# A change to a kernel

A Trainium2 kernel in Tile for eight cores. Each change is traced through the code before it is run; then its result is given, and at the end why.

## The inputs

From the reference program:

~~~python
kernel_name = 'mk_xattn_ffn_d1_seqx_r4_959b85'
~~~

The reference program's inputs, by name, type and shape, before any split over the cores:

~~~text
x: bfloat16 [4, 512, 256]
ctx_512: bfloat16 [4, 1024, 128]
L0_xattn_Wk: bfloat16 [256, 256]
L0_xattn_bk: bfloat16 [256]
L0_xattn_Wq: bfloat16 [256, 256]
L0_xattn_bq: bfloat16 [256]
L0_xattn_Wv: bfloat16 [256, 256]
L0_xattn_bv: bfloat16 [256]
L0_xattn_Wck: bfloat16 [128, 256]
L0_xattn_bck: bfloat16 [256]
L0_xattn_Wcq: bfloat16 [256, 256]
L0_xattn_bcq: bfloat16 [256]
L0_xattn_Wcv: bfloat16 [128, 256]
L0_xattn_bcv: bfloat16 [256]
L0_xattn_Wp: bfloat16 [256, 256]
L0_xattn_bp: bfloat16 [256]
L0_ffn_router_scale: bfloat16 [256]
L0_ffn_router_w: bfloat16 [256, 8]
L0_ffn_gating_w: bfloat16 [8, 2, 512, 256]
L0_ffn_linear_w: bfloat16 [8, 512, 256]
L0_ffn_per_expert_scale: bfloat16 [8]
~~~

## The kernel

This version passes the check below.

~~~python
from concourse import bass, mybir
from concourse.kernels.custom_comms.mesh import tile_mesh_allgather_device
from concourse.kernels.custom_comms.operand import get_peer_info
from concourse.libnrt import PhysicalAddress
F32 = mybir.dt.float32
BF = mybir.dt.bfloat16
HF = mybir.dt.float16
U32 = mybir.dt.uint32
AF = mybir.ActivationFunctionType
ALU = mybir.AluOpType
AX = mybir.AxisListType
GROUPS = [list(range(8))]
SHIFT_SELF = 2.0
SHIFT_CROSS = 6.0
def input_shard_spec():
    return {
        "x": (("core_a", "core_b"), None, None),
        "ctx_512": (("core_a", "core_b"), None, None),
        "L0_ffn_gating_w": (("core_a", "core_b", "hbm"), None, None, None),
    }
def peers_of(arm):
    chip = [PhysicalAddress(arm.pa.node_id, arm.pa.rid, pnc) for pnc in range(8)]
    pas = sorted(chip, key=lambda pa: pa.to_logical())
    rank = [pa.pnc for pa in pas].index(arm.pa.pnc)
    return rank, pas
def bc(ap, dim, n):
    if not isinstance(ap, bass.AP):
        ap = ap[:]
    ap = ap.unsqueeze(dim)
    sh = list(ap.shape)
    sh[dim] = n
    return ap.broadcast_to(sh)
def kernel(tc, ins, outs):
    nc = tc.nc
    out = outs[0]
    PE, V, S, G = nc.tensor, nc.vector, nc.scalar, nc.gpsimd
    pid = nc.partition_id()
    r = pid % 2
    L = lambda n: ins["L0_xattn_" + n]
    FW = lambda n: ins["L0_ffn_" + n]
    with (
        tc.sbuf_pool(name="c", bufs=1) as c,
        tc.sbuf_pool(name="p", bufs=4) as pp,
        tc.psum_pool(name="ps", bufs=2) as psp,
        tc.psum_pool(name="pa", bufs=2) as pap,
        tc.psum_pool(name="pm", bufs=2) as pmp,
        tc.manual_schedule(engines={mybir.EngineType.PE, mybir.EngineType.Activation, mybir.EngineType.Pool}),
    ):
        def slot(dt=F32):
            return psp.tile([128, 2, 512 if dt == F32 else 1024], dt, name="s" + str(dt)[-2:], tag="s")
        def misc(dt=F32):
            return pmp.tile([128, 512 if dt == F32 else 1024], dt, name="m" + str(dt)[-2:], tag="m")
        x_sb = c.tile([128, 4, 256], BF, name="x_sb")
        xv = ins["x"][0].rearrange("(t p) d -> p t d", p=128)
        ctx_sb = c.tile([128, 8, 128], BF, name="ctx_sb")
        W = {}
        for nm in ("Wk", "Wq", "Wcq", "Wck", "Wv", "Wcv", "Wp"):
            W[nm] = c.tile([128, L(nm).shape[0] // 128, 256], BF, name=nm)
        vecs = c.tile([16, 128], BF, name="vecs")
        def ldw(eng, nm):
            eng.dma_start(out=W[nm][:], in_=L(nm).rearrange("(k p) n -> p k n", p=128))
        def ldv(eng, i, t):
            eng.dma_start(out=vecs[2 * i:2 * i + 2, :], in_=t.rearrange("(k p) -> k p", p=128))
        nc.sync.dma_start(out=x_sb[:, 0:2], in_=xv[:, 0:2])
        nc.scalar.dma_start(out=x_sb[:, 2:4], in_=xv[:, 2:4])
        ldw(nc.sync, "Wq")
        nc.scalar.dma_start(out=ctx_sb[:], in_=ins["ctx_512"][0].rearrange("(p t) d -> p t d", p=128))
        ldv(nc.sync, 0, L("bq"))
        ldw(nc.scalar, "Wk")
        ldv(nc.sync, 1, L("bk"))
        ldv(nc.sync, 2, L("bcq"))
        ldv(nc.sync, 3, L("bck"))
        ldw(nc.sync, "Wck")
        ldw(nc.sync, "Wcq")
        ldw(nc.sync, "Wv")
        bvb = c.tile([128, 2, 256], BF, name="bvb")
        nc.sync.dma_start(out=bvb[:, 0], in_=bc(L("bv"), 0, 128))
        ldw(nc.sync, "Wcv")
        nc.sync.dma_start(out=bvb[:, 1], in_=bc(L("bcv"), 0, 128))
        ldv(nc.sync, 4, FW("router_scale"))
        gw = c.tile([128, 8, 256], BF, name="gw")
        nc.sync.dma_start(out=gw[:], in_=FW("gating_w")[0].rearrange("g (b p) d -> p (g b) d", p=128))
        ldw(nc.sync, "Wp")
        xo = c.tile([128, 2, 256], BF, name="xo")
        xov = ins["x"][0].rearrange("(c p two) d -> two p c d", two=2, p=128)
        nc.sync.dma_start(out=xo[:], in_=xov[bass.ds(r, 1)].squeeze(0))
        bpb = c.tile([128, 256], BF, name="bpb")
        nc.sync.dma_start(out=bpb[:], in_=bc(L("bp"), 0, 128))
        pes = c.tile([128, 8], BF, name="pes")
        nc.sync.dma_start(out=pes[:], in_=bc(FW("per_expert_scale"), 0, 128))
        rw = c.tile([128, 2, 8], BF, name="rw")
        nc.sync.dma_start(out=rw[:], in_=FW("router_w").rearrange("(k p) e -> p k e", p=128))
        lw = c.tile([128, 8, 4, 256], BF, name="lw")
        for e in range(0, 8, 2):
            nc.sync.dma_start(out=lw[:, e:e + 2], in_=FW("linear_w")[e:e + 2].rearrange("e (b p) d -> p e b d", p=128))
        half = c.tile([128, 4], F32, name="half")
        G.memset(half[:], -0.5)
        def eye(dt, nm):
            t = c.tile([128, 128], dt, name=nm)
            G.memset(t[:], 1.0)
            G.affine_select(out=t[:], in_=t[:], pattern=[[-1, 128]], compare_op=ALU.is_equal, fill=0.0, base=0,
                            channel_multiplier=1)
            return t
        hmask = c.tile([128, 8], HF, name="hmask")
        G.memset(hmask[:], 1.0)
        G.affine_select(out=hmask[:], in_=hmask[:], pattern=[[-16, 8]], compare_op=ALU.is_ge, fill=0.0, base=0,
                        channel_multiplier=1)
        G.affine_select(out=hmask[:], in_=hmask[:], pattern=[[16, 8]], compare_op=ALU.is_ge, fill=0.0, base=15,
                        channel_multiplier=-1)
        identh = eye(HF, "identh")
        ident = eye(BF, "ident")
        hmf = c.tile([128, 8, 128], HF, name="hmf")
        S.copy(out=hmf[:], in_=bc(hmask[:], 2, 128))
        idf = c.tile([128, 128], F32, name="idf")
        msk = c.tile([128, 64], HF, name="msk")
        psA = [c.tile([128, 4, 256], HF, name=f"psA{i}") for i in range(4)]
        psB = [c.tile([128, 2, 512], HF, name=f"psB{i}") for i in range(4)]
        va = c.tile([128, 4, 16, 17], HF, name="va")
        vca = c.tile([128, 8, 16, 17], HF, name="vca")
        io8 = c.tile([128, 8], F32, name="io8")
        def late_consts():
            G.tensor_copy(out=idf[:], in_=ident[:])
            tri = c.tile([128, 128], F32, name="tri")
            G.memset(tri[:], 1.0)
            G.affine_select(out=tri[:], in_=tri[:], pattern=[[1, 128]], compare_op=ALU.is_ge, fill=0.0, base=0,
                            channel_multiplier=-1)
            G.tensor_copy(out=msk[:], in_=tri[:, bass.ds(r, 64, step=2)])
            G.memset(va[:, :, :, 16:17], 1.0)
            for t in psA:
                G.memset(t[:, :, 0:64], 0.0)
            G.memset(vca[:, :, :, 16:17], 1.0)
            for t in psB:
                G.memset(t[:, :, 0:64], 0.0)
            G.iota(io8[:], pattern=[[1, 8]], base=0, channel_multiplier=0, allow_small_or_imprecise_dtypes=True)
        zw = c.tile([128, 512], HF, name="zw")
        V.memset(zw[:], 0.0)
        wps = pap.tile([128, 512], F32, name="wps", tag="av")
        for _ in range(9):
            PE.matmul(wps[:], lhsT=zw[:, 0:128], rhs=zw[:], start=True, stop=True)
        def ln_stats(src_list, nm):
            n = len(src_list)
            st = c.tile([128, n, 6], F32, name=nm + "st")
            mv = c.tile([128, n, 2], F32, name=nm + "mv")
            rs = c.tile([128, n], F32, name=nm + "rs")
            ve = c.tile([128, n], F32, name=nm + "ve")
            for t in range(n):
                V.bn_stats(out=st[:, t], in_=src_list[t])
            for t in range(n):
                V.bn_aggr(out=mv[:, t], in_=st[:, t])
            V.tensor_scalar(out=ve[:], in0=mv[:, :, 1], scalar1=1e-5, scalar2=None, op0=ALU.add)
            G.tensor_tensor(out=rs[:], in0=ve[:], in1=half[:, 0:n], op=ALU.pow)
            return mv, rs
        ln1 = [ln_stats([x_sb[:, 2 * hf + t] for t in range(2)], "l1%d" % hf) for hf in range(2)]
        late_consts()
        vps = misc(BF)
        PE.transpose(vps[:, 0:8], vecs[0:8, :], ident[0:8, 0:8])
        vec = c.tile([128, 8], F32, name="vec")
        ctxT = c.tile([128, 1024], BF, name="ctxT")
        qT = {"s": c.tile([128, 2, 256], HF, name="qTs"), "c": c.tile([128, 2, 256], HF, name="qTc")}
        qz = {"s": c.tile([128, 2, 8, 256], HF, name="qzs"), "c": c.tile([128, 2, 8, 256], HF, name="qzc")}
        kT = c.tile([128, 2, 512], HF, name="kT")
        kcT = c.tile([128, 2, 1024], HF, name="kcT")
        xn = c.tile([128, 4, 256], HF, name="xn")
        xnT = c.tile([128, 2, 512], HF, name="xnT")
        V.tensor_copy(out=vec[:], in_=vps[:, 0:8])
        def norm_half(hf):
            mv, rs = ln1[hf]
            for t in range(2):
                V.tensor_scalar(out=xn[:, 2 * hf + t], in0=x_sb[:, 2 * hf + t], scalar1=mv[:, t, 0:1],
                                scalar2=rs[:, t:t + 1], op0=ALU.subtract, op1=ALU.mult)
        def xT_half(hf):
            xps = misc(HF)
            for t in range(2):
                for kc in range(2):
                    PE.transpose(xps[:, kc * 256 + t * 128:kc * 256 + t * 128 + 128],
                                 xn[:, 2 * hf + t, kc * 128:(kc + 1) * 128], identh[:])
            V.tensor_copy(out=xnT[:, :, hf * 256:hf * 256 + 256],
                          in_=xps[:, 0:512].rearrange("p (k t) -> p k t", k=2))
        def proj_q(nm, ct, ch, meng):
            b0 = 0 if nm == "s" else 4
            qp = misc()
            for kc in range(2):
                PE.matmul(qp[:, 0:128], lhsT=W["Wq" if nm == "s" else "Wcq"][:, kc, ct * 128:(ct + 1) * 128],
                          rhs=xnT[:, kc, bass.ds(r + ch * 256, 128, step=2)], start=kc == 0, stop=kc == 1)
            V.tensor_scalar(out=qT[nm][:, ct, ch * 128:ch * 128 + 128], in0=qp[:, 0:128],
                            scalar1=vec[:, b0 + ct:b0 + ct + 1], scalar2=None, op0=ALU.add)
            hn = 4 if nm == "s" and ct == 0 and ch == 0 else 8
            for h in range(0, 8, hn):
                meng.tensor_tensor(out=qz[nm][:, ct, h:h + hn, ch * 128:ch * 128 + 128],
                                   in0=bc(qT[nm][:, ct, ch * 128:ch * 128 + 128], 1, hn), in1=hmf[:, h:h + hn],
                                   op=ALU.mult)
        def proj_k(ct, hf, eng):
            kp = misc()
            for kc in range(2):
                PE.matmul(kp[:, 0:256], lhsT=W["Wk"][:, kc, ct * 128:(ct + 1) * 128],
                          rhs=xnT[:, kc, hf * 256:hf * 256 + 256], start=kc == 0, stop=kc == 1)
            o = kT[:, ct, hf * 256:hf * 256 + 256]
            if eng is V:
                V.tensor_scalar(out=o, in0=kp[:, 0:256], scalar1=vec[:, 2 + ct:3 + ct], scalar2=None, op0=ALU.add)
            else:
                S.activation(out=o, in_=kp[:, 0:256], func=AF.Identity, bias=vec[:, 2 + ct:3 + ct])
        def proj_kc(ct, hf, eng):
            kp = misc()
            PE.matmul(kp[:], lhsT=W["Wck"][:, 0, ct * 128:(ct + 1) * 128], rhs=ctxT[:, hf * 512:(hf + 1) * 512],
                      start=True, stop=True)
            o = kcT[:, ct, hf * 512:(hf + 1) * 512]
            if eng is V:
                V.tensor_scalar(out=o, in0=kp[:], scalar1=vec[:, 6 + ct:7 + ct], scalar2=None, op0=ALU.add)
            else:
                S.activation(out=o, in_=kp[:], func=AF.Identity, bias=vec[:, 6 + ct:7 + ct])
        def ev_v(dst, vp, i):
            V.tensor_tensor(out=dst, in0=vp[:].rearrange("p (t h d) -> p t h d", t=2, d=16),
                            in1=bc(bvb[:, i].rearrange("p (h d) -> p h d", d=16), 1, 2), op=ALU.add)
        def proj_v(t0):
            vp = misc()
            for t in range(2):
                for kc in range(2):
                    PE.matmul(vp[:, t * 256:(t + 1) * 256], lhsT=xnT[:, kc, (t0 + t) * 128:(t0 + t + 1) * 128],
                              rhs=W["Wv"][:, kc], start=(kc == 0 and t == 0), stop=kc == 1, skip_group_check=True)
            ev_v(va[:, t0:t0 + 2, :, 0:16], vp, 0)
        def proj_vc(t):
            vp = misc()
            for j in range(2):
                PE.matmul(vp[:, j * 256:(j + 1) * 256], lhsT=ctxT[:, (t + j) * 128:(t + j + 1) * 128],
                          rhs=W["Wcv"][:, 0], start=j == 0, stop=True, skip_group_check=True)
            ev_v(vca[:, t:t + 2, :, 0:16], vp, 1)
        cps = pap.tile([128, 1024], BF, name="cps", tag="av")
        for t in range(8):
            PE.transpose(cps[:, t * 128:(t + 1) * 128], ctx_sb[:, t], ident[:])
        S.copy(out=ctxT[:], in_=cps[:])
        norm_half(0)
        xT_half(0)
        proj_q("s", 0, 0, V)
        proj_k(0, 0, S)
        proj_kc(0, 0, S)
        proj_q("s", 1, 0, V)
        proj_k(1, 0, S)
        norm_half(1)
        def bg_front():
            proj_q("c", 0, 0, V)
            yield
            proj_kc(0, 1, S)
            yield
            proj_v(0)
            yield
            proj_vc(0)
            yield
            proj_vc(2)
            yield
            xT_half(1)
            yield
            proj_vc(4)
            yield
            proj_vc(6)
            yield
            proj_q("c", 1, 0, V)
            yield
            proj_kc(1, 0, V)
            yield
            proj_kc(1, 1, V)
            yield
        def bg_late():
            for ct in range(2):
                proj_q("s", ct, 1, G)
                yield
                proj_k(ct, 1, V)
                yield
            proj_v(2)
            yield
            for ct in range(2):
                proj_q("c", ct, 1, G)
                yield
        gmine = c.tile([128, 2048], BF, name="gmine")
        gT = c.tile([128, 8, 2048], BF, name="gT")
        res = c.tile([128, 2, 256], F32, name="res")
        rws = c.tile([128, 2, 2, 8], BF, name="rws")
        def bg_w():
            for kc in range(2):
                gp = misc(BF)
                for b in range(8):
                    PE.transpose(gp[:, b * 128:b * 128 + 128], gw[:, b, kc * 128:(kc + 1) * 128], ident[:])
                V.tensor_copy(out=gmine[:, kc * 1024:(kc + 1) * 1024], in_=gp[:])
                yield
            tile_mesh_allgather_device(tc, gT[:], gmine[:], "R p f -> S p R f", replica_groups=GROUPS)
            vps = misc(BF)
            PE.transpose(vps[:, 0:10], vecs[0:10, :], ident[0:10, 0:10])
            vecb = c.tile([128, 2], BF, name="vecb")
            V.tensor_copy(out=vecb[:], in_=vps[:, 8:10])
            rwf = c.tile([128, 2, 8], F32, name="rwf")
            V.tensor_tensor(out=rwf[:], in0=rw[:], in1=bc(vecb[:, 0:2], 2, 8), op=ALU.mult)
            V.tensor_copy(out=rws[:, :, 0], in_=rwf[:])
            V.tensor_tensor(out=rws[:, :, 1], in0=rwf[:], in1=rws[:, :, 0], op=ALU.subtract)
            for ch in range(2):
                G.tensor_tensor(out=res[:, ch], in0=xo[:, ch], in1=bpb[:], op=ALU.add)
            yield
        def score(dst, nm, kt, h, k0, q0, n):
            ct, hh = h // 8, h % 8
            PE.matmul(dst, lhsT=kt[:, ct, k0 * 128:(k0 + 1) * 128], rhs=qz[nm][:, ct, hh, q0:q0 + n], start=True,
                      stop=True, skip_group_check=True)
        class Acc:
            def __init__(self, vt):
                self.t = pap.tile([128, 16, 17], F32, name="av", tag="av")
                self.vt, self.first = vt, True
            def run(self, jobs):
                for h, P, kb in jobs:
                    PE.matmul(self.t[:, h, :], lhsT=P, rhs=self.vt[:, kb, h, :], start=self.first, stop=True,
                              skip_group_check=True)
                    self.first = False
        def do_exp(o, i, shift):
            S.activation(out=o, in_=i, func=AF.Exp, scale=0.25, bias=-shift)
        def domask(pt, n):
            dv = pt[:, :, 64:192].rearrange("p h (a b) -> p h a b", a=2)
            (G if n == 4 else V).tensor_tensor(out=dv, in0=dv, in1=bc(bc(msk[:], 1, 2), 1, n), op=ALU.mult)
        def unit_selfA(u):
            sl = slot()
            pt = psA[u % 4]
            hs = range(4 * u, 4 * u + 4)
            for i, h in enumerate(hs):
                o = (i % 2) * 192
                score(sl[:, i // 2, o:o + 64], "s", kT, h, 1, 64, 64)
                score(sl[:, i // 2, o + 64:o + 192], "s", kT, h, 0, 0, 128)
            do_exp(pt[:, :, 64:256].rearrange("p (a b) c -> p a b c", a=2),
                   sl[:, :, 0:384].rearrange("p a (b c) -> p a b c", b=2), SHIFT_SELF)
            domask(pt, 4)
            return [(h, pt[:, i, 128 * j:128 * j + 128], 1 - j) for i, h in enumerate(hs) for j in range(2)]
        def unit_selfB(u):
            sl = slot()
            pt = psB[u % 4]
            hs = range(2 * u, 2 * u + 2)
            for i, h in enumerate(hs):
                score(sl[:, i, 0:64], "s", kT, h, 3, 192, 64)
                score(sl[:, i, 64:192], "s", kT, h, 2, 128, 128)
                score(sl[:, i, 192:320], "s", kT, h, 0, 128, 128)
                score(sl[:, i, 320:448], "s", kT, h, 1, 128, 128)
            do_exp(pt[:, :, 64:512], sl[:, :, 0:448], SHIFT_SELF)
            domask(pt, 2)
            return [(h, pt[:, i, 128 * j:128 * j + 128], kb) for i, h in enumerate(hs)
                    for j, kb in enumerate((3, 2, 0, 1))]
        def unit_cross(ch, h):
            sl = slot()
            for k in range(8):
                score(sl[:, k // 4, (k % 4) * 128:(k % 4) * 128 + 128], "c", kcT, h, k, ch * 128, 128)
            pt = pp.tile([128, 2, 512], HF, name="pc")
            do_exp(pt[:], sl[:], SHIFT_CROSS)
            return [(h, pt[:, k // 4, (k % 4) * 128:(k % 4) * 128 + 128], k) for k in range(8)]
        def normalize(acc, nm):
            rc = c.tile([128, 16], F32, name="rc" + nm)
            y = c.tile([128, 16, 16], F32, name="y" + nm)
            V.reciprocal(out=rc[:], in_=acc.t[:, :, 16])
            V.tensor_tensor(out=y[:], in0=acc.t[:, :, 0:16], in1=bc(rc[:], 2, 16), op=ALU.mult)
            return y
        x2 = c.tile([128, 2, 256], F32, name="x2")
        fT = c.tile([128, 2, 256], HF, name="fT")
        fL = c.tile([128, 2, 256], HF, name="fL")
        xs = c.tile([128, 8, 2, 128], HF, name="xs")
        fin = c.tile([128, 2, 256], BF, name="fin")
        lnf, cws = {}, {}
        def post(ch, ys, yc):
            n = str(ch)
            Q0 = ch * 128
            y = c.tile([128, 256], F32, name="y" + n)
            V.tensor_tensor(out=y[:], in0=ys[:].rearrange("p a b -> p (a b)"),
                            in1=yc[:].rearrange("p a b -> p (a b)"), op=ALU.add)
            yield
            yT = c.tile([128, 2, 256], BF, name="yT" + n)
            yp = misc()
            for kc in range(2):
                PE.transpose(yp[:, kc * 128:(kc + 1) * 128], y[:, kc * 128:(kc + 1) * 128], idf[:])
            V.tensor_copy(out=yT[:, 0], in_=yp[:, 0:256])
            V.tensor_tensor(out=yT[:, 1], in0=yp[:, 0:256], in1=yT[:, 0], op=ALU.subtract)
            yield
            op = misc()
            for j in range(4):
                PE.matmul(op[:, 0:256], lhsT=yT[:, j // 2, (j % 2) * 128:(j % 2) * 128 + 128], rhs=W["Wp"][:, j % 2],
                          start=j == 0, stop=j == 3)
            V.tensor_tensor(out=x2[:, ch], in0=op[:, 0:256], in1=res[:, ch], op=ALU.add)
            mv, rs = ln_stats([x2[:, ch]], "l2" + n)
            xf = c.tile([128, 256], F32, name="xf" + n)
            V.tensor_scalar(out=xf[:], in0=x2[:, ch], scalar1=mv[:, 0, 0:1], scalar2=rs[:, 0:1], op0=ALU.subtract,
                            op1=ALU.mult)
            lnf[ch] = (mv, rs)
            yield
            fp = misc()
            for kc in range(2):
                PE.transpose(fp[:, kc * 128:kc * 128 + 128], xf[:, kc * 128:(kc + 1) * 128], idf[:])
            fpv = fp[:, 0:256].rearrange("p (a b) -> p a b", a=2)
            V.tensor_copy(out=fT[:, :, Q0:Q0 + 128], in_=fpv)
            V.tensor_tensor(out=fL[:, :, Q0:Q0 + 128], in0=fpv, in1=fT[:, :, Q0:Q0 + 128], op=ALU.subtract)
            yield
        def router(ch):
            n = str(ch)
            Q0 = ch * 128
            mv, rs = lnf[ch]
            lp = misc()
            for j in range(4):
                PE.matmul(lp[:, 0:16], lhsT=(fT, fL)[j // 2][:, j % 2, Q0:Q0 + 128],
                          rhs=rws[:, j % 2].rearrange("p a b -> p (a b)"), start=j == 0, stop=j == 3)
            ms = c.tile([128, 2], F32, name="ms" + n)
            V.tensor_tensor(out=ms[:, 0:1], in0=rs[:], in1=rs[:], op=ALU.mult)
            V.tensor_tensor(out=ms[:, 0:1], in0=ms[:, 0:1], in1=mv[:, :, 1], op=ALU.mult)
            V.tensor_scalar(out=ms[:, 0:1], in0=ms[:, 0:1], scalar1=1e-6, scalar2=None, op0=ALU.add)
            G.tensor_tensor(out=ms[:, 1:2], in0=ms[:, 0:1], in1=half[:, 0:1], op=ALU.pow)
            lg2 = c.tile([128, 2, 8], F32, name="lg2" + n)
            lg = c.tile([128, 8], F32, name="lg" + n)
            V.tensor_copy(out=lg2[:], in_=lp[:, 0:16].rearrange("p (b e) -> p b e", b=2))
            V.tensor_tensor(out=lg[:], in0=lg2[:, 0], in1=lg2[:, 1], op=ALU.add)
            mx = c.tile([128, 8], F32, name="mx" + n)
            mi = c.tile([128, 8], U32, name="mi" + n)
            mif = c.tile([128, 2], F32, name="mif" + n)
            V.max(out=mx[:], in_=lg[:])
            dd = c.tile([128, 1], F32, name="dd" + n)
            V.tensor_tensor(out=dd[:], in0=mx[:, 0:1], in1=mx[:, 1:2], op=ALU.subtract)
            V.tensor_tensor(out=dd[:], in0=dd[:], in1=ms[:, 1:2], op=ALU.mult)
            V.max_index(out=mi[:], in_max=mx[:], in_values=lg[:])
            V.tensor_copy(out=mif[:], in_=mi[:, 0:2])
            yield
            yield
            th = c.tile([128, 1], F32, name="th" + n)
            S.activation(out=th[:], in_=dd[:], func=AF.Tanh, scale=1.0 / 32.0)
            c2 = c.tile([128, 2], F32, name="c2" + n)
            V.tensor_scalar(out=c2[:, 0:1], in0=th[:], scalar1=0.5, scalar2=0.5, op0=ALU.mult, op1=ALU.add)
            V.tensor_scalar(out=c2[:, 1:2], in0=th[:], scalar1=-0.5, scalar2=0.5, op0=ALU.mult, op1=ALU.add)
            oh = c.tile([128, 2, 8], F32, name="oh" + n)
            for k in range(2):
                V.tensor_scalar(out=oh[:, k], in0=io8[:], scalar1=mif[:, k:k + 1], scalar2=c2[:, k:k + 1],
                                op0=ALU.is_equal, op1=ALU.mult)
            cwf = c.tile([128, 8], F32, name="cwf" + n)
            V.tensor_tensor(out=cwf[:], in0=oh[:, 0], in1=oh[:, 1], op=ALU.add)
            if ch == 1:
                cw = c.tile([128, 8], F32, name="cw" + n)
                V.tensor_tensor(out=cw[:], in0=cwf[:], in1=pes[:], op=ALU.mult)
                cws[ch] = cw
                yield
                return
            cw = c.tile([128, 8], BF, name="cw" + n)
            V.tensor_tensor(out=cw[:], in0=cwf[:], in1=pes[:], op=ALU.mult)
            yield
            yield
            for e0 in (0, 2, 4, 6):
                cb = misc()
                for e in range(2):
                    PE.matmul(cb[:, e * 128:e * 128 + 128], lhsT=cw[:, e0 + e:e0 + e + 1].broadcast_to([128, 128]),
                              rhs=ident[:], start=True, stop=True, skip_group_check=True)
                V.tensor_tensor(out=xs[:, e0:e0 + 2], in0=bc(fT[:, :, 0:128], 1, 2),
                                in1=bc(cb[:, 0:256].rearrange("p (e t) -> p e t", e=2), 2, 2), op=ALU.mult)
                yield
        def gate(dst, e, g, hb, ch, first):
            for kc in range(2):
                w0 = kc * 1024 + g * 512 + hb * 128
                PE.matmul(dst, lhsT=gT[:, e, w0:w0 + 128],
                          rhs=xs[:, e, kc] if (g == 1 and ch == 0) else fT[:, kc, ch * 128:(ch + 1) * 128],
                          start=(kc == 0 and first), stop=kc == 1, skip_group_check=True)
        NBG = 6
        GA = c.tile([128, NBG, 2, 4, 128], BF, name="GA")
        def gates_bg(g):
            for e in range(NBG):
                for hp in range(2):
                    gb = misc()
                    for b in range(2):
                        gate(gb[:, b * 128:(b + 1) * 128], e, g, 2 * hp + b, 0, b == 0)
                    V.tensor_copy(out=GA[:, e, g, 2 * hp:2 * hp + 2],
                                  in_=gb[:, 0:256].rearrange("p (a b) -> p a b", a=2))
                    yield
        def gates_direct(e, ch):
            gp = slot()
            for g in range(2):
                for hb in range(4):
                    gate(gp[:, g, hb * 128:(hb + 1) * 128], e, g, hb, ch, hb == 0)
            ge = pp.tile([128, 512], BF, name="ge")
            S.activation(out=ge[:], in_=gp[:, 0], func=AF.Gelu_apprx_tanh)
            a2 = pp.tile([128, 4, 128], BF, name="a2")
            V.tensor_tensor(out=a2[:].rearrange("p a b -> p (a b)"), in0=gp[:, 1], in1=ge[:], op=ALU.mult)
            return a2
        def down(dst, at, e, first, last):
            for hb in range(4):
                PE.matmul(dst, lhsT=at[:, hb], rhs=lw[:, e, hb], start=(first and hb == 0), stop=(last and hb == 3),
                          skip_group_check=True)
        def run(*gens):
            for g in gens:
                yield from g
        def step():
            next(bg[0], None)
        def postA():
            for _ in post(0, ys["s0"], ys["c0"]):
                yield
                yield
            g0, rt = gates_bg(0), router(0)
            for _ in rt:
                next(g0, None)
                next(g0, None)
                yield
            for i, _ in enumerate(run(g0, gates_bg(1))):
                if i % 2:
                    yield
        units = [("s0", lambda u=u: unit_selfA(u)) for u in range(4)]
        units += [("c0", lambda h=h: unit_cross(0, h)) for h in range(16)]
        units += [("s1", lambda u=u: unit_selfB(u)) for u in range(8)]
        units += [("c1", lambda h=h: unit_cross(1, h)) for h in range(16)]
        bg = [run(bg_front(), bg_w(), bg_late())]
        n_unit = 0
        acc, cur, ys = None, None, {}
        def retire(p):
            nonlocal acc, cur
            key, js = p
            if key != cur:
                if cur is not None:
                    ys[cur] = normalize(acc, cur)
                    if cur == "c0":
                        for _ in bg[0]:
                            pass
                        bg[0] = postA()
                acc, cur = Acc(va if key[0] == "s" else vca), key
            acc.run(js)
        fifo = []
        for key, fn in units:
            fifo.append((key, fn()))
            n_unit += 1
            for _ in range(2 if n_unit <= 2 else 1):
                step()
            if len(fifo) > 2:
                retire(fifo.pop(0))
        for p in fifo:
            retire(p)
        ys["c1"] = normalize(acc, "c1")
        for _ in bg[0]:
            pass
        pB, rB = post(1, ys["s1"], ys["c1"]), router(1)
        def hot(g):
            with tc.high_priority():
                next(g, None)
        hot(pB)
        oA = pap.tile([128, 256], F32, name="oA", tag="av")
        at = c.tile([128, NBG, 4, 128], BF, name="at")
        gel = c.tile([128, NBG, 4, 128], BF, name="gel")
        for e in range(0, NBG, 2):
            S.activation(out=gel[:, e:e + 2], in_=GA[:, e:e + 2, 0], func=AF.Gelu_apprx_tanh)
        a6 = gates_direct(6, 0)
        hot(pB)
        a7 = gates_direct(7, 0)
        hot(pB)
        for e in range(0, NBG, 2):
            V.tensor_tensor(out=at[:, e:e + 2], in0=GA[:, e:e + 2, 1], in1=gel[:, e:e + 2], op=ALU.mult)
        for e in range(NBG):
            down(oA[:], at[:, e], e, e == 0, False)
        hot(pB)
        prev = gates_direct(0, 1)
        hot(rB)
        down(oA[:], a6, 6, False, False)
        down(oA[:], a7, 7, False, True)
        V.tensor_tensor(out=fin[:, 0], in0=oA[:], in1=x2[:, 0], op=ALU.add)
        accB = x2[:, 1]
        for e in range(8):
            nxt = gates_direct(e + 1, 1) if e < 7 else None
            if e == 0:
                for _ in range(4):
                    hot(rB)
            ob = misc()
            down(ob[:, 0:256], prev, e, True, True)
            o = fin[:, 1] if e == 7 else c.tile([128, 256], F32, name=f"accB{e % 2}")[:]
            V.scalar_tensor_tensor(out=o, in0=ob[:, 0:256], scalar=cws[1][:, e:e + 1], in1=accB, op0=ALU.mult,
                                   op1=ALU.add)
            accB, prev = o, nxt
        recv = c.tile([128, 2, 8, 256], BF, name="recv")
        ov = out.rearrange("b (c p two) d -> c p b two d", two=2, p=128)
        with tc.collective(replica_groups=GROUPS, shared_outs=[recv[:]], sems=2) as cc:
            for arm in tc.SwitchCoreId([mybir.EngineType.Pool, mybir.EngineType.SP]):
                rank, pas = peers_of(arm)
                if rank:
                    info = get_peer_info(pas[rank], pas[0])
                    for ch in range(2):
                        cc.remote_dma(recv[:, ch, rank], fin[:, ch], remote_sem=cc.sems[ch], pid=info.peer_pid,
                                      routing_id=info.peer_routing_id, dma_engine_mask=info.peer_dma_mask)
                else:
                    cc.wait_entry_barrier(synchronizes=[recv[:]])
                    inc = sum(bin(get_peer_info(pas[q], pas[0]).peer_dma_mask).count("1") for q in range(1, 8))
                    for ch in range(2):
                        nc.sync.dma_start(out=ov[ch, :, 0, 0], in_=fin[:, ch])
                        cc.wait_inc(cc.sems[ch], inc, acquire=[recv[:]])
                        nc.sync.dma_start(out=ov[ch, :, 0, 1], in_=recv[:, ch, 1])
                        nc.sync.dma_start(out=ov[ch, :, 1:4],
                                          in_=recv[:, ch, 2:8].rearrange("p (b two) d -> p b two d", two=2))
~~~

## The check

Each version is built for the chip and then run in the instruction-level simulator with its race detector on. The run must end, and the outputs must be finite and agree with the reference within bounds. A version can fail by a data race, a semaphore race, a deadlock, NaN or inf, wrong values, a read of memory that it has not written, or a refusal by the build. The simulator fills memory that was never written with NaN and refuses most reads of bytes that still belong to an earlier tile. Tile gives a tile its slot at its first write; tiles of one tag take their slots in the order in which the code first writes them, while other ready work may be reordered; a deadlock over slots is found when the kernel is built.

## Change 1, to the kernel above

~~~diff
--- before.py
+++ after.py
@@ -6,12 +6,15 @@
 BF = mybir.dt.bfloat16
 HF = mybir.dt.float16
 U32 = mybir.dt.uint32
+I32 = mybir.dt.int32
 AF = mybir.ActivationFunctionType
 ALU = mybir.AluOpType
 AX = mybir.AxisListType
 GROUPS = [list(range(8))]
 SHIFT_SELF = 2.0
 SHIFT_CROSS = 6.0
+Z_MAX = 60000.0
+P_MIN = 2.0 ** -17
 def input_shard_spec():
     return {
         "x": (("core_a", "core_b"), None, None),
@@ -118,6 +121,9 @@
         va = c.tile([128, 4, 16, 17], HF, name="va")
         vca = c.tile([128, 8, 16, 17], HF, name="vca")
         io8 = c.tile([128, 8], F32, name="io8")
+        nkey = c.tile([128, 2, 16], F32, name="nkey")
+        rlim = c.tile([128, 4, 16], F32, name="rlim")
+        onef = c.tile([128, 1], F32, name="onef")
         def late_consts():
             G.tensor_copy(out=idf[:], in_=ident[:])
             tri = c.tile([128, 128], F32, name="tri")
@@ -132,6 +138,13 @@
             for t in psB:
                 G.memset(t[:, :, 0:64], 0.0)
             G.iota(io8[:], pattern=[[1, 8]], base=0, channel_multiplier=0, allow_small_or_imprecise_dtypes=True)
+            G.iota(nkey[:], pattern=[[256, 2], [0, 16]], base=2, channel_multiplier=2,
+                   allow_small_or_imprecise_dtypes=True)
+            G.memset(rlim[:], 1.0 / (1024 * P_MIN))
+            for ch in range(2):
+                G.tensor_scalar(out=rlim[:, 2 * ch], in0=nkey[:, ch], scalar1=P_MIN, scalar2=-1.0, op0=ALU.mult,
+                                op1=ALU.pow)
+            G.memset(onef[:], 1.0)
         zw = c.tile([128, 512], HF, name="zw")
         V.memset(zw[:], 0.0)
         wps = pap.tile([128, 512], F32, name="wps", tag="av")
@@ -343,11 +356,12 @@
             pt = pp.tile([128, 2, 512], HF, name="pc")
             do_exp(pt[:], sl[:], SHIFT_CROSS)
             return [(h, pt[:, k // 4, (k % 4) * 128:(k % 4) * 128 + 128], k) for k in range(8)]
+        rcs = c.tile([128, 4, 16], F32, name="rcs")
         def normalize(acc, nm):
-            rc = c.tile([128, 16], F32, name="rc" + nm)
+            rc = rcs[:, ("s0", "c0", "s1", "c1").index(nm)]
             y = c.tile([128, 16, 16], F32, name="y" + nm)
-            V.reciprocal(out=rc[:], in_=acc.t[:, :, 16])
-            V.tensor_tensor(out=y[:], in0=acc.t[:, :, 0:16], in1=bc(rc[:], 2, 16), op=ALU.mult)
+            V.reciprocal(out=rc, in_=acc.t[:, :, 16])
+            V.tensor_tensor(out=y[:], in0=acc.t[:, :, 0:16], in1=bc(rc, 2, 16), op=ALU.mult)
             return y
         x2 = c.tile([128, 2, 256], F32, name="x2")
         fT = c.tile([128, 2, 256], HF, name="fT")
@@ -356,12 +370,13 @@
         fin = c.tile([128, 2, 256], BF, name="fin")
         lnf, cws = {}, {}
         def post(ch, ys, yc):
-            n = str(ch)
-            Q0 = ch * 128
-            y = c.tile([128, 256], F32, name="y" + n)
+            y = c.tile([128, 256], F32, name="y" + str(ch))
             V.tensor_tensor(out=y[:], in0=ys[:].rearrange("p a b -> p (a b)"),
                             in1=yc[:].rearrange("p a b -> p (a b)"), op=ALU.add)
             yield
+            yield from post_y(ch, y[:], str(ch))
+        def post_y(ch, y, n):
+            Q0 = ch * 128
             yT = c.tile([128, 2, 256], BF, name="yT" + n)
             yp = misc()
             for kc in range(2):
@@ -387,8 +402,9 @@
             V.tensor_copy(out=fT[:, :, Q0:Q0 + 128], in_=fpv)
             V.tensor_tensor(out=fL[:, :, Q0:Q0 + 128], in0=fpv, in1=fT[:, :, Q0:Q0 + 128], op=ALU.subtract)
             yield
-        def router(ch):
-            n = str(ch)
+        def router(ch, n=None):
+            again = n is not None
+            n = n or str(ch)
             Q0 = ch * 128
             mv, rs = lnf[ch]
             lp = misc()
@@ -426,7 +442,7 @@
                                 op0=ALU.is_equal, op1=ALU.mult)
             cwf = c.tile([128, 8], F32, name="cwf" + n)
             V.tensor_tensor(out=cwf[:], in0=oh[:, 0], in1=oh[:, 1], op=ALU.add)
-            if ch == 1:
+            if ch == 1 or again:
                 cw = c.tile([128, 8], F32, name="cw" + n)
                 V.tensor_tensor(out=cw[:], in0=cwf[:], in1=pes[:], op=ALU.mult)
                 cws[ch] = cw
@@ -444,11 +460,11 @@
                 V.tensor_tensor(out=xs[:, e0:e0 + 2], in0=bc(fT[:, :, 0:128], 1, 2),
                                 in1=bc(cb[:, 0:256].rearrange("p (e t) -> p e t", e=2), 2, 2), op=ALU.mult)
                 yield
-        def gate(dst, e, g, hb, ch, first):
+        def gate(dst, e, g, hb, ch, first, scaled=True):
             for kc in range(2):
                 w0 = kc * 1024 + g * 512 + hb * 128
                 PE.matmul(dst, lhsT=gT[:, e, w0:w0 + 128],
-                          rhs=xs[:, e, kc] if (g == 1 and ch == 0) else fT[:, kc, ch * 128:(ch + 1) * 128],
+                          rhs=xs[:, e, kc] if (g == 1 and ch == 0 and scaled) else fT[:, kc, ch * 128:(ch + 1) * 128],
                           start=(kc == 0 and first), stop=kc == 1, skip_group_check=True)
         NBG = 6
         GA = c.tile([128, NBG, 2, 4, 128], BF, name="GA")
@@ -461,11 +477,11 @@
                     V.tensor_copy(out=GA[:, e, g, 2 * hp:2 * hp + 2],
                                   in_=gb[:, 0:256].rearrange("p (a b) -> p a b", a=2))
                     yield
-        def gates_direct(e, ch):
+        def gates_direct(e, ch, scaled=True):
             gp = slot()
             for g in range(2):
                 for hb in range(4):
-                    gate(gp[:, g, hb * 128:(hb + 1) * 128], e, g, hb, ch, hb == 0)
+                    gate(gp[:, g, hb * 128:(hb + 1) * 128], e, g, hb, ch, hb == 0, scaled)
             ge = pp.tile([128, 512], BF, name="ge")
             S.activation(out=ge[:], in_=gp[:, 0], func=AF.Gelu_apprx_tanh)
             a2 = pp.tile([128, 4, 128], BF, name="a2")
@@ -475,6 +491,102 @@
             for hb in range(4):
                 PE.matmul(dst, lhsT=at[:, hb], rhs=lw[:, e, hb], start=(first and hb == 0), stop=(last and hb == 3),
                           skip_group_check=True)
+        def true_max_pass():
+            brow = c.tile([1, 4, 256], BF, name="brow")
+            for i, nm in enumerate(("bq", "bk", "bcq", "bck")):
+                nc.sync.dma_start(out=brow[:, i], in_=L(nm).unsqueeze(0))
+            ones = c.tile([1, 512], BF, name="ones")
+            G.memset(ones[:], 1.0)
+            jm = c.tile([128, 513], F32, name="jm")
+            G.iota(jm[:], pattern=[[1, 513]], base=-1, channel_multiplier=-2, allow_small_or_imprecise_dtypes=True)
+            nmask = c.tile([128, 2, 512], F32, name="nmask")
+            for ch in range(2):
+                V.tensor_scalar(out=nmask[:, ch], in0=jm[:, bass.ds((pid + 1) % 2, 512)], scalar1=256.0 * ch,
+                                scalar2=-1e30, op0=ALU.is_gt, op1=ALU.mult)
+            qf = c.tile([16, 2, 256], F32, name="qf")
+            kf = c.tile([16, 512], F32, name="kf")
+            kcf = c.tile([16, 1024], F32, name="kcf")
+            vf = c.tile([128, 12, 16], F32, name="vf")
+            sm = c.tile([128, 512], F32, name="sm")
+            pf = c.tile([128, 1024], F32, name="pf")
+            pT = c.tile([128, 8, 128], F32, name="pT")
+            st = c.tile([128, 4], F32, name="stf")
+            yf = c.tile([128, 2, 256], F32, name="yf")
+            with tc.For_i(0, 16, 1) as h:
+                hd = bass.ds(h * 16, 16)
+                def proj(dst, nm, bi, src, n):
+                    ps = misc()
+                    for kc in range(len(src)):
+                        PE.matmul(ps[0:16, 0:n], lhsT=W[nm][:, kc, hd], rhs=src[kc], start=kc == 0, stop=False)
+                    PE.matmul(ps[0:16, 0:n], lhsT=brow[:, bi, hd], rhs=ones[:, 0:n], start=False, stop=True)
+                    V.tensor_copy(out=dst, in_=ps[0:16, 0:n])
+                own = [xnT[:, kc, bass.ds(r, 256, step=2)] for kc in range(2)]
+                proj(qf[:, 0], "Wq", 0, own, 256)
+                proj(qf[:, 1], "Wcq", 2, own, 256)
+                proj(kf[:], "Wk", 1, [xnT[:, kc] for kc in range(2)], 512)
+                for hf in range(2):
+                    proj(kcf[:, hf * 512:hf * 512 + 512], "Wck", 3, [ctxT[:, hf * 512:hf * 512 + 512]], 512)
+                vp = misc()
+                for b in range(12):
+                    o = vp[:, b * 16:b * 16 + 16]
+                    if b < 4:
+                        for kc in range(2):
+                            PE.matmul(o, lhsT=xnT[:, kc, b * 128:b * 128 + 128], rhs=W["Wv"][:, kc, hd],
+                                      start=b == 0 and kc == 0, stop=False, skip_group_check=True)
+                    else:
+                        PE.matmul(o, lhsT=ctxT[:, (b - 4) * 128:(b - 3) * 128], rhs=W["Wcv"][:, 0, hd], start=False,
+                                  stop=False, skip_group_check=True)
+                    PE.matmul(o, lhsT=ones[:, 0:128], rhs=bvb[0:1, int(b >= 4), hd], start=False, stop=True,
+                              skip_group_check=True)
+                V.tensor_copy(out=vf[:].rearrange("p a b -> p (a b)"), in_=vp[:, 0:192])
+                for ch in range(2):
+                    for typ in range(2):
+                        sl = slot()
+                        for i in range(typ + 1):
+                            PE.matmul(sl[:, i], lhsT=qf[:, typ, ch * 128:ch * 128 + 128],
+                                      rhs=(kcf if typ else kf)[:, i * 512:i * 512 + 512], start=True, stop=True)
+                        if typ:
+                            src = sl[:].rearrange("p a b -> p (a b)")
+                        else:
+                            V.tensor_tensor(out=sm[:], in0=sl[:, 0], in1=nmask[:, ch], op=ALU.add)
+                            src = sm[:]
+                        n = 512 * (typ + 1)
+                        V.tensor_reduce(out=st[:, 0:1], in_=src, axis=AX.X, op=ALU.max)
+                        V.tensor_scalar(out=st[:, 1:2], in0=st[:, 0:1], scalar1=-0.25, scalar2=None, op0=ALU.mult)
+                        S.activation(out=pf[:, 0:n], in_=src, func=AF.Exp, scale=0.25, bias=st[:, 1:2])
+                        V.tensor_reduce(out=st[:, 2:3], in_=pf[:, 0:n], axis=AX.X, op=ALU.add)
+                        V.reciprocal(out=st[:, 3:4], in_=st[:, 2:3])
+                        for b4 in range(typ + 1):
+                            tp = misc()
+                            for b in range(4):
+                                PE.transpose(tp[:, b * 128:b * 128 + 128],
+                                             pf[:, b4 * 512 + b * 128:b4 * 512 + b * 128 + 128], idf[:])
+                            V.tensor_copy(out=pT[:, b4 * 4:b4 * 4 + 4].rearrange("p a b -> p (a b)"), in_=tp[:])
+                        ap = misc()
+                        for b in range(n // 128):
+                            PE.matmul(ap[:, 0:16], lhsT=pT[:, b], rhs=vf[:, 4 * typ + b], start=b == 0,
+                                      stop=b == n // 128 - 1)
+                        if typ:
+                            V.scalar_tensor_tensor(out=yf[:, ch, hd], in0=ap[:, 0:16], scalar=st[:, 3:4],
+                                                   in1=yf[:, ch, hd], op0=ALU.mult, op1=ALU.add)
+                        else:
+                            V.tensor_scalar(out=yf[:, ch, hd], in0=ap[:, 0:16], scalar1=st[:, 3:4], scalar2=None,
+                                            op0=ALU.mult)
+            af = c.tile([128, 2, 256], F32, name="af")
+            for ch in range(2):
+                for _ in post_y(ch, yf[:, ch], "f%d" % ch):
+                    pass
+                for _ in router(ch, "f%d" % ch):
+                    pass
+                V.tensor_copy(out=af[:, ch], in_=x2[:, ch])
+            with tc.For_i(0, 8, 1) as e:
+                for ch in range(2):
+                    a = gates_direct(e, ch, scaled=False)
+                    ob = misc()
+                    down(ob[:, 0:256], a, e, True, True)
+                    V.scalar_tensor_tensor(out=af[:, ch], in0=ob[:, 0:256], scalar=cws[ch][:, bass.ds(e, 1)],
+                                           in1=af[:, ch], op0=ALU.mult, op1=ALU.add)
+            V.tensor_copy(out=fin[:], in_=af[:])
         def run(*gens):
             for g in gens:
                 yield from g
@@ -560,6 +672,19 @@
             V.scalar_tensor_tensor(out=o, in0=ob[:, 0:256], scalar=cws[1][:, e:e + 1], in1=accB, op0=ALU.mult,
                                    op1=ALU.add)
             accB, prev = o, nxt
+        zin = c.tile([128, 4, 16], F32, name="zin")
+        zok = c.tile([128, 4, 16], F32, name="zok")
+        nok = c.tile([128, 1], F32, name="nok")
+        nok_i = c.tile([1, 1], I32, name="nok_i")
+        V.tensor_tensor(out=zin[:], in0=rcs[:], in1=rlim[:], op=ALU.is_le)
+        V.scalar_tensor_tensor(out=zok[:], in0=rcs[:], scalar=1.0 / Z_MAX, in1=zin[:], op0=ALU.is_gt, op1=ALU.mult)
+        V.tensor_reduce(out=nok[:], in_=zok[:], axis=AX.XY, op=ALU.add)
+        np_ = misc()
+        PE.matmul(np_[0:1, 0:1], lhsT=nok[:], rhs=onef[:], start=True, stop=True)
+        V.tensor_copy(out=nok_i[:], in_=np_[0:1, 0:1])
+        n_ok = nc.values_load(nok_i[0:1, 0:1], min_val=0, max_val=8192)
+        with tc.If(n_ok < 8192):
+            true_max_pass()
         recv = c.tile([128, 2, 8, 256], BF, name="recv")
         ov = out.rearrange("b (c p two) d -> c p b two d", two=2, p=128)
         with tc.collective(replica_groups=GROUPS, shared_outs=[recv[:]], sems=2) as cc:
~~~

### Trace

1. The diff in order.
 - Header: adds `I32`, `Z_MAX`, `P_MIN`.
 - Constants: adds `nkey`, `rlim`, `onef` in pool `c`, filled in `late_consts` by Pool.
 - `normalize`: the four `rc` tiles become slices of `rcs` [128,4,16].
 - `post` is split, with `post_y(ch, y, n)` holding the rest; `router` takes a name, and `gate`/`gates_direct` take `scaled`.
 - `true_max_pass` is new: about fourteen tiles in `c`, two `For_i` loops, tags `m` and `s` in PSUM.
 - Tail: `zin`, `zok`, `nok`, `nok_i`, one matmul into `misc()`, a register load and `tc.If(n_ok < 8192)` before `recv` and the collective.

2. Is `rlim` right and written before it is read? `nkey[p, ch]` = 2 + 2p + 256·ch: 2 at p=0, 256 at p=127, and 258 to 512 for ch=1. `rlim[:, 0]` and `[:, 2]` become (key·2^-17)^-1; rows 1 and 3 keep 1/(1024·2^-17) = 128. The memset covers all four rows first, and Tile orders the overlapping writes. `rcs` is indexed s0, c0, s1, c1, and all four `normalize` calls happen before the test. Closed.

3. Can the count be right? `zok` is `(rcs > 1/60000) * zin`, a 0 or 1 over 64 elements. `axis=AX.XY` reduces 4×16 per partition to at most 64, and the matmul with `onef` sums 128 partitions: at most 8192, exact in fp32. `lhsT=nok[:]` is [128,1], `rhs=onef[:]` is [128,1], and the output is [1,1]. The copy converts to int32 in SBUF, so the register load does not touch PSUM. Closed.

4. Mask in the new pass. `jm[p, i]` = i - 1 - 2p with 513 columns. For r=0 the slice starts at 1, so column j is j - 2p, masked when above 256·ch; the query is 2p + 256·ch, correct. For r=1 the slice starts at 0 and gives j - 1 - 2p; the query is 2p + 1 + 256·ch, correct. The last column reached is 512, inside 513. Closed.

5. PSUM groups. In `proj` the first matmul has `start=True` and the `brow` one closes, rows 0 to 15. In `vp`, only b=0, kc=0 starts; block 1 at columns 16 to 31 finds its bits clear and overwrites, as does block 11 at 176 to 191. The Trainium skill's page on PSUM states that a matmul without the first flag overwrites where the bit is clear. `sl[:, i]` is 512 fp32, one bank. Banks: `s` 2×2, `av` 2, `m` 2, eight in all, with no new tag. Closed.

6. Is `yf[:, ch, hd]` read before it is written? typ=0 writes it by `tensor_scalar`; typ=1 then adds. h=0, h=7 and h=15 cover columns 0–15, 112–127 and 240–255. VectorE inputs are at most one from PSUM: `ap` with `yf`, `sl` with `nmask`. Closed.

7. Does the branch disturb later readers? It rewrites `x2`, `fT`, `fL`, and lastly `fin`, before the collective reads `fin`. All earlier readers are printed before it, and Tile tracks their accesses. Each core's condition may differ, but nothing inside the branch waits on another core. Closed.

8. Does pool `c`, with `bufs=1` and every name its own tag, still fit? Growth is large, so the total is formed in bytes per partition. First the passing kernel.
 - `x_sb` 2048, `ctx_sb` 2048, weights W 6144, `vecs` 256, `bvb` 1024, `gw` 4096, `xo` 1024, `bpb` 512, `lw` 16384, `ident`+`identh` 512, `hmf` 2048, `idf` 512, `msk` 128: 36736.
 - `psA` 8192, `psB` 8192, `va` 2176, `vca` 4352, `tri` 512, `zw` 1024: 24448, running 61184.
 - `ctxT` 2048, `qT` 2048, `qz` 16384, `kT` 2048, `kcT` 4096, `xn` 2048, `xnT` 2048: 30720, running 91904.
 - `gmine` 4096, `gT` 32768, `res` 2048: running 130816.
 - Pool `p`, four buffers each of `pc` 2048, `ge` 1024, `a2` 1024: 16384, running 147200.
 - `x2` 2048, `fT` 1024, `fL` 1024, `xs` 4096, `fin` 1024: running 156416.
 - `GA` 12288, `at` 6144, `gel` 6144, `recv` 8192: running 189184.
 - Six y tiles 6144, `yT` 2048, `xf` 2048, `accB` 2048: 201472, before small statistics tiles.
 The Trainium skill's SBUF page gives 224 KiB active and about 208 KiB usable, 212992 bytes, so the passing kernel fits with roughly 11 KB less its small tiles.

9. The added tiles.
 - `brow` 4·256·2 = 2048, `ones` 1024 (one-partition tiles still reserve these bytes on all partitions).
 - `jm` 2052, `nmask` 4096, `qf` 2048, `kf` 2048, `kcf` 4096, `vf` 768, `sm` 2048, `pf` 4096, `pT` 4096, `stf` 16, `yf` 2048, `af` 2048: with the first line 32532.
 - `post_y` under `f0`, `f1`: two `yT` of 1024 and two `xf` of 1024, 4096 more, giving 36628.
 - `nkey` 128, `rlim` 256, `zin` 256, `zok` 256 and small router tiles add about 2 KB.
 The total is at least 201472 + 36628 = 238100 bytes, about 25 KB above 212992 and also above the full 229376.

10. Can an old slot be reused to absorb this? Without `offset=`, slots are shared only within one tag. Names such as `kcf`, `pT`, `nmask` and `yTf0` are all new, and no pool is closed before `true_max_pass`. The tiles exist in the build whether or not the branch is taken at run time. No printed line returns the space of `gw`, `qz` or `psA` to other tags.

11. Weighing. The arithmetic, mask, predicate and PSUM use hold as printed. The SBUF sum exceeds capacity by a wide margin on every schedule, and it is met when slots are assigned, before simulation. A remaining doubt is whether the allocator recycles dead tags. The forecast is that the build refuses the kernel for lack of SBUF space.

Verdict before the run: the build refuses it (chance of passing: 24 in 100).

### Result

The version was refused by the build.

~~~text
AssertionError: tensor_scalar on nc.gpsimd: op0=mult and op1=pow must each be one of bypass, add, subtract, mult, max, min, is_equal, is_gt, is_ge, is_le, is_lt, the Pool engine's TENSOR_SCALAR op set (neuron-cc: NCC_IXCG966 "Instruction engine check failed (Pool)"; a bit-vector op pair is a Vector-engine-only form there, NCC_IBIR766). not_equal and the bit-vector ops run on nc.vector.tensor_scalar; divide, pow, mod and abs_max on neither engine's tensor_scalar
~~~

## Trying a fix

The message refuses a `tensor_scalar` on `nc.gpsimd` with op0=mult and op1=pow. It comes from the added `G.tensor_scalar(out=rlim[:, 2 * ch], ...)` in `late_consts`, which forms (key * P_MIN)^-1 at once. VectorE's `tensor_scalar` has no `pow` either, so moving the line would not help; the printed `G.tensor_tensor` uses are another instruction. A repair has to supply the product and then its inverse: Pool keeps `mult`, and `V.reciprocal`, as in `normalize`, inverts in place without an exponent tile. No other `tensor_scalar` names `pow`. A second line of the change also asks for an unavailable form: `L(nm).unsqueeze(0)` calls `unsqueeze` on a DRAM tensor handle, which has no such attribute. `bc` takes `ap[:]` first for that reason, so the `brow` load needs `L(nm)[:]`.

~~~diff
--- before.py
+++ after.py
@@ -143,6 +143,6 @@
             G.memset(rlim[:], 1.0 / (1024 * P_MIN))
             for ch in range(2):
-                G.tensor_scalar(out=rlim[:, 2 * ch], in0=nkey[:, ch], scalar1=P_MIN, scalar2=-1.0, op0=ALU.mult,
-                                op1=ALU.pow)
+                G.tensor_scalar(out=rlim[:, 2 * ch], in0=nkey[:, ch], scalar1=P_MIN, scalar2=None, op0=ALU.mult)
+                V.reciprocal(out=rlim[:, 2 * ch], in_=rlim[:, 2 * ch])
             G.memset(onef[:], 1.0)
         zw = c.tile([128, 512], HF, name="zw")
@@ -495,5 +495,5 @@
             brow = c.tile([1, 4, 256], BF, name="brow")
             for i, nm in enumerate(("bq", "bk", "bcq", "bck")):
-                nc.sync.dma_start(out=brow[:, i], in_=L(nm).unsqueeze(0))
+                nc.sync.dma_start(out=brow[:, i], in_=L(nm)[:].unsqueeze(0))
             ones = c.tile([1, 512], BF, name="ones")
             G.memset(ones[:], 1.0)
~~~

Pool keeps only the allowed `mult`, and VectorE inverts positive values from 2 to 512 times 2^-17; Tile orders these writes before the comparison. The `brow` source becomes a [1, 256] access pattern matching its destination. No tile is added. The main risk is still the SBUF total of about 238100 bytes from steps 8 and 9, unless space of finished tiles is reused; the loops with register offsets may also hide a further refusal. Chance of passing: 45 in 100.

The patched version was refused by the build.

~~~text
ValueError: Not enough space for pool "c" with 220.5625 kb per partition, max_allocated=0 in MemoryType.SB. There was 207.8740234375 kb per partition left
Pool allocated at kernel.py:45
~~~

### A second try, on top of the first

The first try cleared both refusals; the space fault that they hid, foreseen in steps 8 to 11, now shows. Pool `c` asks for 220.5625 kb per partition where 207.8740234375 kb are left, and pool `p` needs 16 kb more for four buffers of `pc`, `ge` and `a2`. So `c` must lose at least 28.7 kb. `true_max_pass` set this off: each of its tiles, and each `yT` and `xf` named with `f0` or `f1`, is a tag of its own in a pool with `bufs=1`. A repair can give these tiles slots whose tiles are finished. The branch reads none of `gw`, `kcT`, `va`, `vca`, `qzs`, `psA` or `psB`, so their tags can host thirteen new tiles; `post_y` can reuse its own tags. That saves about 36 kb and keeps the arithmetic.

~~~diff
--- before.py
+++ after.py
@@ -378,5 +378,5 @@
         def post_y(ch, y, n):
             Q0 = ch * 128
-            yT = c.tile([128, 2, 256], BF, name="yT" + n)
+            yT = c.tile([128, 2, 256], BF, name="yT" + n, tag="yT" + n[-1])
             yp = misc()
             for kc in range(2):
@@ -391,5 +391,5 @@
             V.tensor_tensor(out=x2[:, ch], in0=op[:, 0:256], in1=res[:, ch], op=ALU.add)
             mv, rs = ln_stats([x2[:, ch]], "l2" + n)
-            xf = c.tile([128, 256], F32, name="xf" + n)
+            xf = c.tile([128, 256], F32, name="xf" + n, tag="xf" + n[-1])
             V.tensor_scalar(out=xf[:], in0=x2[:, ch], scalar1=mv[:, 0, 0:1], scalar2=rs[:, 0:1], op0=ALU.subtract,
                             op1=ALU.mult)
@@ -493,24 +493,24 @@
                           skip_group_check=True)
         def true_max_pass():
-            brow = c.tile([1, 4, 256], BF, name="brow")
+            brow = c.tile([1, 4, 256], BF, name="brow", tag="psA0")
             for i, nm in enumerate(("bq", "bk", "bcq", "bck")):
                 nc.sync.dma_start(out=brow[:, i], in_=L(nm)[:].unsqueeze(0))
-            ones = c.tile([1, 512], BF, name="ones")
+            ones = c.tile([1, 512], BF, name="ones", tag="psA1")
             G.memset(ones[:], 1.0)
-            jm = c.tile([128, 513], F32, name="jm")
+            jm = c.tile([128, 513], F32, name="jm", tag="va")
             G.iota(jm[:], pattern=[[1, 513]], base=-1, channel_multiplier=-2, allow_small_or_imprecise_dtypes=True)
-            nmask = c.tile([128, 2, 512], F32, name="nmask")
+            nmask = c.tile([128, 2, 512], F32, name="nmask", tag="vca")
             for ch in range(2):
                 V.tensor_scalar(out=nmask[:, ch], in0=jm[:, bass.ds((pid + 1) % 2, 512)], scalar1=256.0 * ch,
                                 scalar2=-1e30, op0=ALU.is_gt, op1=ALU.mult)
-            qf = c.tile([16, 2, 256], F32, name="qf")
-            kf = c.tile([16, 512], F32, name="kf")
-            kcf = c.tile([16, 1024], F32, name="kcf")
-            vf = c.tile([128, 12, 16], F32, name="vf")
-            sm = c.tile([128, 512], F32, name="sm")
-            pf = c.tile([128, 1024], F32, name="pf")
-            pT = c.tile([128, 8, 128], F32, name="pT")
+            qf = c.tile([16, 2, 256], F32, name="qf", tag="psA2")
+            kf = c.tile([16, 512], F32, name="kf", tag="psA3")
+            kcf = c.tile([16, 1024], F32, name="kcf", tag="qzs")
+            vf = c.tile([128, 12, 16], F32, name="vf", tag="psB3")
+            sm = c.tile([128, 512], F32, name="sm", tag="psB0")
+            pf = c.tile([128, 1024], F32, name="pf", tag="gw")
+            pT = c.tile([128, 8, 128], F32, name="pT", tag="kcT")
             st = c.tile([128, 4], F32, name="stf")
-            yf = c.tile([128, 2, 256], F32, name="yf")
+            yf = c.tile([128, 2, 256], F32, name="yf", tag="psB1")
             with tc.For_i(0, 16, 1) as h:
                 hd = bass.ds(h * 16, 16)
@@ -573,5 +573,5 @@
                             V.tensor_scalar(out=yf[:, ch, hd], in0=ap[:, 0:16], scalar1=st[:, 3:4], scalar2=None,
                                             op0=ALU.mult)
-            af = c.tile([128, 2, 256], F32, name="af")
+            af = c.tile([128, 2, 256], F32, name="af", tag="psB2")
             for ch in range(2):
                 for _ in post_y(ch, yf[:, ch], "f%d" % ch):
~~~

Each new tile is no larger than its slot, and every earlier user is printed before `tc.If`, so no slot should wait on a later reader. Pool `c` falls to about 184.5 kb, which with 16 kb for `p` leaves about 7 kb. Risks: the default tag must equal the tile's name, as `accB` suggests; slots are first written inside a branch and loops; and further refusals of the register-offset code may still be hidden. Chance of passing: 57 in 100.

The patched version passed the check.

The run confirms that the patched version builds and passes, though not on a chip. It does not show that any core took the branch, so the branch's tiles in the shared slots may never have been written. The patch cures the fault and keeps the change. It gives up only separate slots, so the branch's tiles wait for earlier users; the `qzc` slot could serve as another host. No run tested the `brow` edit, or any single tag, alone. The second try says that the first "cleared both refusals", but only the `pow` refusal was shown by a message; the one over `L(nm).unsqueeze(0)` was read from the code and never seen in a run.

## Why change 1 failed

Pool's `tensor_scalar` takes only the ops that the build lists, and each of `op0` and `op1` must be on that list. The rule comes from the message. The other `pow` uses are `G.tensor_tensor`, a different instruction, and that form builds in the passing kernel. `late_consts()` is traced long before `true_max_pass()`, so this refusal came ahead of anything in the branch.

The second fault is a sum. A pool holds one slot set for each tag, whether or not a branch that uses it is taken, and `c` and `p` must fit in SBUF together. Before the change they fitted, as step 8 adds up. The usable size comes from the message, and the Trainium skill's SBUF page gives about the same.

On a chip. The build refuses this version, so no program exists and nothing reaches a chip.

The trace in hindsight. The build's refusal was forecast, but the first message came from another fault: steps 8 to 11 rest on SBUF space, and that message names a rule on which ops the instruction takes.

Step 2 is where that fault was missed. It says `rlim` rows "become (key·2^-17)^-1" and closes without checking that `pow` is legal in Pool's `tensor_scalar`.

Step 11 is false in "The arithmetic, mask, predicate and PSUM use hold as printed": the `pow` line does not build. It also did not foresee that tracing would stop at that line before any space was assigned.

Steps 8 to 10 hold in what decides the second fault. The first try was refused for space in pool `c`, and the patched version, whose new tiles share old tags, passed.

To carry over. When a change adds a `tensor_scalar`, check `op0` and `op1` each against the ops that its engine accepts for that instruction. By the message, `pow` is accepted in it on neither Pool nor VectorE, and `pow` passing in Pool's `tensor_tensor` says nothing about it. Then add up the tags of every pool, since one refusal can hide a shortage of space behind it.
